# A change to a kernel

A Trainium2 kernel in raw Bass. Each change is traced through the code before it is run; then its result is given, and at the end why.

## The inputs

From the reference program:

~~~python
kernel_name = 'mk_perceiver_d1_seqx_r4_82c844'
~~~

The reference program's inputs, by name, type and shape:

~~~text
x: float32 [1, 256, 512]
ctx_2048: float32 [1, 4096, 512]
L0_xattn_Wq: float32 [512, 512]
L0_xattn_bq: float32 [512]
L0_xattn_Wkv: float32 [512, 1024]
L0_xattn_bkv: float32 [1024]
L0_xattn_Wp: float32 [512, 512]
L0_xattn_bp: float32 [512]
L0_attn_W_D_Q: float32 [512, 384]
L0_attn_W_U_Q: float32 [384, 2048]
L0_attn_W_Q_R: float32 [384, 1024]
L0_attn_W_D_KV: float32 [512, 128]
L0_attn_W_U_K: float32 [128, 2048]
L0_attn_W_K_R: float32 [512, 1024]
L0_attn_W_U_V: float32 [128, 2048]
L0_attn_W_O: float32 [2048, 512]
L0_ffn_w_gate: float32 [2048, 512]
L0_ffn_w_up: float32 [2048, 512]
L0_ffn_w_down: float32 [512, 2048]
~~~

## The kernel

This version passes the check below. Parts that the changes do not touch are left out, as marked.

~~~python
from contextlib import ExitStack
import math
import numpy as np
import concourse.bass as bass
from concourse import mybir
F32 = mybir.dt.float32
BF16 = mybir.dt.bfloat16
F16 = mybir.dt.float16
I32 = mybir.dt.int32
ALU = mybir.AluOpType
ACT = mybir.ActivationFunctionType
AX = mybir.AxisListType.X
P = 128
D = 512
N = 256
QT = N // P
M = 4096
KC = D // P
H, HD = 16, 32
G = 4
HG = H // G
TOK = 512
STEPS = M // TOK
SLOTS = 2 * HG
UNITS = H * QT
SCW = 1024
NCH = M // SCW
MAGIC = 12582912.0
EPS = 1e-5
F16_TOP = 16384.0
K_DVE = 3
TINY = 1e-30
LN255 = math.log(255.0)
BY_DVE = (0,)
NH, DH, DR = 16, 128, 64
DCQ, DCV = 384, 128
QC = DCQ // P
I = 2048
IB = I // P
def build(nc, x, ctxT, wkv, bkvT, wq, bq, wp, bp, wdq, wuq, wqr, wdkv, wuk, wkr, wuv, wo,
          wg, wu, wd, ident, identb, rotate, cosT, sinT, had, out):
    with ExitStack() as es:
        sk_dram = nc.dram_tensor("key_scales", [G, P, P], F32).ap()
        ARENA = 208896 // 4
        arena = es.enter_context(nc.sbuf_tensor("arena", [P, ARENA], F32))
        top = [0]
        def at(off, shape, dt=F32):
            n = int(np.prod(shape)) * (2 if dt in (BF16, F16) else 4)
            ap = arena[:, off // 4:(off + n) // 4]
            if dt != F32:
                ap = ap.bitcast(dt)
            if len(shape) == 2:
                ap = ap.rearrange("p (a b) -> p a b", a=shape[0])
            elif len(shape) == 3:
                ap = ap.rearrange("p (a b c) -> p a b c", a=shape[0], b=shape[1])
            return ap
        def place(nbytes):
            off = top[0]
            top[0] += (nbytes + 31) // 32 * 32
            assert top[0] <= ARENA * 4, top[0]
            return off
# ... lines 62 to 75 left out
        EXTENTS = 2 + STEPS + 2 * (G - 1)
        def small(shape, dt=F32, name=[0]):
            name[0] += 1
            return es.enter_context(nc.sbuf_tensor(f"small{name[0]}", [P] + shape, dt))
# ... lines 80 to 124 left out
        ebias = small([2])
        rsum = small([UNITS, 2])
        rtot = small([UNITS])
        rinv = small([UNITS])
        ps = es.enter_context(nc.psum_tensor("ps", [P, 8, 512], F32))
        def sem(name):
            return es.enter_context(nc.semaphore(name))
        ld_ctx = [sem(f"ld_ctx{j}") for j in range(STEPS)]
        ld_wkv = [sem("ld_wk"), sem("ld_wv")]
        xm, xr_, xs, xhi, xlo, xlu, xlp = (sem(n) for n in (
            "absmax_done", "absmax_spread", "split_scale", "high_parts", "low_parts", "scaled_by_pool",
            "low_parts_by_pool"))
        ld_x, ld_wq, ld_const, ld_bq = sem("ld_x"), sem("ld_wq"), sem("ld_const"), sem("ld_bq")
# ... lines 138 to 163 left out
        WCH = 2048
# ... lines 165 to 214 left out
        MEAN_AT = (0, 6, 12)
        BF = 92
# ... lines 217 to 232 left out
        def rope_after(n):
            r = n - (UQ0 - 1)
            return r if 0 <= r < NROPE else None
        def rope_raw(r):
            return JOBS[KR0 + r][0]
        def butterflies(eng, t, cols, mark, done):
            for stage in range(4):
                src, dst = tt[stage % 2], tt[(stage + 1) % 2]
                a, b = (m[:, t, :].rearrange("p (n two m w) -> p n two m w", two=2, m=1 << stage, w=P)
                        for m in (src, dst))
                eng.tensor_tensor(b[:, :, 0, :, cols], a[:, :, 0, :, cols], a[:, :, 1, :, cols],
                                  ALU.add).then_inc(mark, 1)
                eng.tensor_tensor(b[:, :, 1, :, cols], a[:, :, 0, :, cols], a[:, :, 1, :, cols],
                                  ALU.subtract).then_inc(mark, 1)
                eng.wait_ge(mark, 8 * t + 2 * stage + 2)
            eng.sem_inc(done, 1)
        def pairs(dst, w, src, kc, blocks):
            return [(dst[:, b:b + 2, :], [(lambda k, m=m: w(k, m), src, kc) for m in (b, b + 1)])
                    for b in range(0, blocks, 2)]
# ... lines 252 to 269 left out
        JOBS = jobs()
        NJ = len(JOBS)
        KR0, QR0, UK0, UQ0, V0 = 2, 6, 10, 18, 26
        NROPE = NH // 2
        need_w = {0: ["dq"], 1: ["dkv"], KR0: ["kr"], QR0: ["qr"], UK0: ["uk"], UQ0: ["uq"], V0: ["uv"]}
        block = es.enter_context(nc.Block())
        SLOT_END = UNITS + 3
        V_LAG = 3
        PRE = STEPS + V_LAG
        def tasks(s):
            g = (s + SLOTS) // SLOTS
            i = (s + SLOTS) % SLOTS
            return [(g, 2 * i), (g, 2 * i + 1)] if g < G else []
        def skb_half(h, half):
            return 2 * h + half
        def weights_extent(g, v):
            return v if g == 0 else STEPS + 2 * g + v
        def ctx_extent(j):
            return 2 + j
        def extent(e):
            if 2 <= e < 2 + STEPS:
                tok = slice((e - 2) * TOK, (e - 1) * TOK)
                return stage[(e - 2) % len(stage)], [part[:, :, tok] for part in ctx16]
            return wstage[e % 2], w16[e % 2]
        def weights_due(s):
            g, i = (s + SLOTS) // SLOTS, (s + SLOTS) % SLOTS
            if i == SLOTS // 2 - 2 and 1 <= g < G:
                return weights_extent(g, 1)
            if i == SLOTS - 2 and g + 1 < G:
                return weights_extent(g + 1, 0)
            return None
        @block.sync
        def _(sp):
# ... lines 303 to 360 left out
        def proj_bank(n):
            return 4 if STEPS <= n < 2 * STEPS else 7
        def turn_bank(n):
            return 3 if n < STEPS and n % 2 else 5
        def p_bank(u, q):
            return 5 if u >= UNITS - SLOTS and q % 2 else 4
        @block.tensor
        def _(pe):
            pe.wait_ge(ld_const, 48)
            read = {}
            def free(bank):
                if bank in read:
                    pe.wait_ge(*read[bank])
            def turn_latents():
                for t in range(QT):
                    pe.wait_ge(s_xn, t + 1)
                    for k in range(KC):
                        last = pe.transpose(ps[:, t, k * P:(k + 1) * P], xn[:, t, k * P:(k + 1) * P], id32[:, :])
                    last.then_inc(s_xnT, 1)
            def project_queries(t):
                pe.wait_ge(ld_wq, 16)
                pe.wait_ge(s_xnTe, QT)
                for k in range(KC):
                    last = pe.matmul(ps[:, t, :], xnT[:, k, t * P:(t + 1) * P], wq_sb[:, k, :],
                                     start=(k == 0), stop=(k == KC - 1))
                last.then_inc(s_q, 1)
            def turn_queries():
                pe.wait_ge(s_qb, QT)
                pe.wait_ge(xs, ctx_extent(STEPS))
                for t in range(QT):
                    for g in range(G):
                        last = pe.transpose(ps[:, 2, :].bitcast(BF16)[:, (t * G + g) * P:(t * G + g + 1) * P],
                                            qb[:, t, g * P:(g + 1) * P], idb[:, :])
                last.then_inc(s_qT, 1)
            def project(g, t, ks):
                v, j = t // STEPS, t % STEPS
                n = g * 2 * STEPS + t
                bank = proj_bank(n)
                if ks[0] == 0:
                    if g == 0 and not v:
                        pe.wait_ge(xlo, ctx_extent(j) + 1)
                        pe.wait_ge(xlp, j + 1)
                    if j == 0 and g:
                        pe.wait_ge(xlo, weights_extent(g, v) + 1)
                    free(bank)
                tok = slice(j * TOK, (j + 1) * TOK)
                for k in ks:
                    for i, (wpart, cpart) in enumerate(((0, 0), (0, 1), (1, 0))):
                        last = pe.matmul(ps[:, bank, :], w16[v][wpart][:, k, :], ctx16[cpart][:, k, tok],
                                         start=(k == 0 and i == 0), stop=(k == KC - 1 and i == 2))
                if ks[-1] == KC - 1:
                    last.then_inc(vproj if v else kproj, 1)
                    read[bank] = (vevac if v else kevac, g * STEPS + j + 1)
            def spread_max(e):
                if e is None:
                    return
                pe.wait_ge(xm, e + 1)
                if e < 2 + STEPS:
                    if e:
                        pe.wait_ge(xs, e)
                    dst = ps[:, 2, 0:P]
                else:
                    free(6)
                    dst = ps[:, 6, 0:P]
                    read[6] = (xs, e + 1)
                pe.matmul(dst, xmax[:, e:e + 1].broadcast_to([P, P]), id32[:, :], start=True,
                          stop=True).then_inc(xr_, 1)
            def spread_ctx(j):
                if j < STEPS:
                    spread_max(ctx_extent(j))
            def turn_keys(g, j):
                if not 0 <= j < STEPS:
                    return
                n = g * STEPS + j
                bank = turn_bank(n)
                pe.wait_ge(kevac, n + 1)
                free(bank)
                for b in range(4):
                    last = pe.transpose(ps[:, bank, b * P:(b + 1) * P], k32[:, n % 2, b * P:(b + 1) * P], id32[:, :])
                last.then_inc(kx, 1)
                read[bank] = (kxu, n + 1)
            def turn_back(g, j):
                if not 0 <= j < STEPS:
                    return
                free(6)
                n = g * STEPS + j
                pe.wait_ge(kbr, n + 1)
                for b in range(4):
                    last = pe.transpose(ps[:, 6, :].bitcast(BF16)[:, b * P:(b + 1) * P],
                                        kb[:, n % 2, b * P:(b + 1) * P], idb[:, :])
                last.then_inc(kbt, 1)
                read[6] = (kbe, n + 1)
            def turn_scales(g, t):
                if t == STEPS + 3:
                    free(6)
                    pe.wait_ge(kxu, (g + 1) * STEPS)
                    pe.transpose(ps[:, 6, 0:P], skall[:, :], id32[:, :]).then_inc(skt, 1)
                    read[6] = (sktE, g + 1)
            def scores(u, c):
                h, t = u // QT, u % QT
                g, r = h // HG, 32 * (h % HG)
                n = u * NCH + c
                if u == 0 and c == 0:
                    pe.wait_ge(s_qTe, 1)
                if n >= 2:
                    pe.wait_ge(scu, n - 1)
                elif n == 1:
                    free(3)
                if c == 0:
                    pe.wait_ge(kbe, (g + 1) * STEPS)
                for b in range(2):
                    last = pe.matmul(ps[:, 2 * (n % 2) + b, :], qT[r:r + HD, g, t * P:(t + 1) * P],
                                     kT[r:r + HD, g % 2, c * SCW + b * 512:c * SCW + (b + 1) * 512],
                                     start=True, stop=True)
                last.then_inc(scs, 1)
            def turn_p(u, q):
                if q % 2 == 0:
                    pe.wait_ge(pr, 2 * u + q // 2 + 1)
                bank = p_bank(u, q)
                free(bank)
                for b in range(8):
                    last = pe.transpose(ps[:, bank, :].bitcast(BF16)[:, b * P:(b + 1) * P],
                                        p_int[:, (8 * q + b) * P:(8 * q + b + 1) * P], idb[:, :])
                last.then_inc(tp, 1)
                read[bank] = (tdve, u + 1) if q in BY_DVE else (tact, 3 * u + q)
            def values(u):
                h = u // QT
                g, r = h // HG, 32 * (h % HG)
                free(6)
                pe.wait_ge(tdve, u + 1)
                pe.wait_ge(tact, 3 * u + 3)
                pe.wait_ge(vst, NCH * (g + 1))
                for b in range(32):
                    last = pe.matmul(ps[:, 6, 0:HD], pT[:, b, :], vI[:, g % 2, b, r:r + HD],
                                     start=(b == 0), stop=(b == 31))
                last.then_inc(pv, 1)
                read[6] = (pvu, u + 1)
            def turn_values(g, c):
                free(6)
                pe.wait_ge(vint, NCH * g + c + 1)
                for b in range(8):
                    last = pe.transpose(ps[:, 6, :].bitcast(BF16)[:, b * P:(b + 1) * P],
                                        vb[:, c % 2, b * P:(b + 1) * P], idb[:, :])
                last.then_inc(vtr, 1)
                read[6] = (vst, NCH * g + c + 1)
            spread_max(0)
            turn_latents()
            spread_max(1)
            project_queries(0)
            spread_max(ctx_extent(0))
            project_queries(1)
            for i in range(PRE):
                spread_ctx(i + 1)
                turn_keys(0, i - 1)
                if i < STEPS:
                    project(0, i, range(KC))
                turn_back(0, i - 2)
                if i >= V_LAG:
                    project(0, STEPS + i - V_LAG, range(KC))
                if i == STEPS + 1:
                    turn_scales(0, STEPS + 3)
            turn_queries()
            spread_max(weights_extent(1, 0))
            for s in range(SLOT_END):
                todo = tasks(s)
                now = 0 <= s < UNITS
                late = 0 <= s - 2 < UNITS
                if todo:
                    (g, t0), (_, t1) = todo
                    turn_keys(g, t0 - 1)
                if now:
                    scores(s, 0)
                if 0 <= s - 3 < UNITS:
                    values(s - 3)
                if todo:
                    project(g, t0, [0])
                if late:
                    turn_p(s - 2, 0)
                if todo:
                    project(g, t0, [1])
                if now:
                    scores(s, 1)
                if todo:
                    project(g, t0, [2, 3])
                if late:
                    turn_p(s - 2, 1)
                if now and s % SLOTS < 2:
                    turn_values(s // SLOTS, 2 * (s % SLOTS))
                if todo:
                    turn_back(g, t0 - 2)
                    turn_scales(g, t0)
                if now:
                    scores(s, 2)
                if todo:
                    project(g, t1, [0])
                if late:
                    turn_p(s - 2, 2)
                if todo:
                    turn_keys(g, t0)
                if now:
                    scores(s, 3)
                if todo:
                    spread_max(weights_due(s - 1))
                    project(g, t1, [1])
                if todo:
                    project(g, t1, [2, 3])
                if late:
                    turn_p(s - 2, 3)
                if todo:
                    turn_back(g, t0 - 1)
                    turn_scales(g, t1)
                if now and s % SLOTS < 2:
                    turn_values(s // SLOTS, 2 * (s % SLOTS) + 1)
            for t in range(QT):
                pe.wait_ge(pvu, UNITS)
                for g in range(G):
                    last = pe.transpose(ps[:, t, g * P:(g + 1) * P], o_all[:, t, g * P:(g + 1) * P], id32[:, :])
                last.then_inc(oxt, 1)
            pe.wait_ge(wpp, G)
            for t in range(QT):
                pe.wait_ge(oxe, t + 1)
                for g in range(G):
                    last = pe.matmul(ps[:, 2 + t, :], oTx[:, g, t * P:(t + 1) * P], wp_sb[:, g, :],
                                     start=(g == 0), stop=(g == G - 1))
                last.then_inc(oxp, 1)
            for t in range(QT):
                pe.wait_ge(s_xn, QT + t + 1)
                for k in range(KC):
                    last = pe.transpose(ps[:, 4 + t, k * P:(k + 1) * P], xn2[:, t, k * P:(k + 1) * P], id32[:, :])
                last.then_inc(s_xnT, 1)
            pe.wait_ge(s_xnTe, 2 * QT)
            pe.wait_ge(ld_rope, 48)
            for n, (dst, products) in enumerate(JOBS):
                for name in need_w.get(n, []):
                    pe.wait_ge(ld_a[name], 16)
                if n == QR0:
                    pe.wait_ge(pja, 1)
                    pe.wait_ge(pjd, 1)
                if n >= 6:
                    pe.wait_ge(pjd if n % 2 else pja, (n - 6) // 2 + 1)
                width = 512 // len(products)
                for b, (lhs, rhs, kc) in enumerate(products):
                    for k in range(kc):
                        last = pe.matmul(ps[:, n % 6, b * width:(b + 1) * width], lhs(k), rhs(k),
                                         start=(k == 0), stop=(k == kc - 1))
                last.then_inc(pj, 1)
                r = rope_after(n)
                if r is not None:
                    pe.wait_ge(pjd if r % 2 else pja, (KR0 + r) // 2 + 1)
                    if r >= 2:
                        pe.wait_ge(rpu, r - 1)
                    for b in range(2):
                        last = pe.matmul(ps[:, 6 + r % 2, b * N:(b + 1) * N], rot_sb, rope_raw(r)[:, b, :],
                                         start=True, stop=True)
                    last.then_inc(rp, 1)
            pe.wait_ge(pja, NJ // 2)
            pe.wait_ge(pjd, NJ // 2)
            def scores2(h):
                if h == 0:
                    pe.wait_ge(rpu, NROPE)
                if h >= 2:
                    pe.wait_ge(ex2, h - 1)
                a = DR * (h % 2)
                for t in range(QT):
                    o = ps[:, h % 2, t * N:(t + 1) * N]
                    q = slice(t * P, (t + 1) * P)
                    pe.matmul(o, qbT[:, h, q], kbT[:, h, :], start=True, stop=False)
                    last = pe.matmul(o, qrT[a:a + DR, h // 2, q], krT[a:a + DR, h // 2, :], start=False, stop=True)
                last.then_inc(sc2, 1)
            def turn2(h):
                pe.wait_ge(pn2, h + 1)
                if h >= 2:
                    pe.wait_ge(pe2, h - 1)
                for kt in range(QT):
                    for t in range(QT):
                        last = pe.transpose(ps[:, 2 + h % 2, kt * N + t * P:kt * N + (t + 1) * P],
                                            e2[:, h % 2, t, kt * P:(kt + 1) * P], id32[:, :])
                last.then_inc(pt2, 1)
            def values2(h):
                pe.wait_ge(pe2, h + 1)
                if h >= 2:
                    pe.wait_ge(as2, h - 1)
                for kt in range(QT):
                    last = pe.matmul(ps[:, 4 + h % 2, 0:N], v2[:, kt, h * DH:(h + 1) * DH], pT2[:, h % 2, kt, :],
                                     start=(kt == 0), stop=(kt == QT - 1))
                if h in MEAN_AT:
                    a = MEAN_AT.index(h)
                    pe.wait_ge(wgs, 4 * (a + 1))
                    pe.wait_ge(ones_s, 1)
                    last = pe.matmul(ps[:, 4, N:N + 4], ones, wsum[:, 4 * a:4 * a + 4], start=True, stop=True)
                last.then_inc(av2, 1)
            def project2(h):
                pe.wait_ge(as2, h + 1)
                if h == 0:
                    pe.wait_ge(ld_wo, 16)
                for t in range(QT):
                    pe.matmul(ps[:, 6 + t, :], oT2[:, h, t * P:(t + 1) * P], wo_sb[:, h, :],
                              start=(h == 0), stop=(h == NH - 1)).then_inc(wo2, 1)
# ... lines 659 to 685 left out
            def hadamard(n):
                pe.wait_ge(ue, n + 1)
                if n >= 2:
                    pe.wait_ge(ye, n - 1)
                for b in range(4):
                    last = pe.matmul(ps[:, 6 + n % 2, b * P:(b + 1) * P], uT[:, n % 2, b, :], had_sb,
                                     start=True, stop=True)
                last.then_inc(hp, 1)
            def down(t):
                pe.wait_ge(tie, 2 * t + 2)
                if t == 0:
                    pe.wait_ge(wdr, 4)
                for b in range(IB):
                    last = pe.matmul(ps[:, 2 + t, :], tiT[:, b, t * P:(t + 1) * P],
                                     wdb[b // 4][:, (b % 4) * D:(b % 4 + 1) * D], start=(b == 0), stop=(b == IB - 1))
                last.then_inc(dn, 1)
            def turn_ti(t):
                for half in range(2):
                    pe.wait_ge(tis, 2 * t + half + 1)
                    if t:
                        pe.wait_ge(tie, half + 1)
                    for b in range(8):
                        last = pe.transpose(ps[:, half, :].bitcast(BF16)[:, b * P:(b + 1) * P],
                                            ti[:, t, (8 * half + b) * P:(8 * half + b + 1) * P], idb[:, :])
                    last.then_inc(tit, 1)
# ... lines 711 to 728 left out
        def _(dve):
            linked = [0]
            def link(ins):
                linked[0] += 1
                ins.then_inc(chain, 1)
                dve.wait_ge(chain, linked[0])
            def round_to(dst, src, mark):
                dve.tensor_scalar(dst, src, MAGIC, -MAGIC, ALU.add, ALU.add).then_inc(mark, 1)
            def layernorm(src, dst, n):
                for t in range(QT):
                    link(dve.bn_stats(stats[:, t, :], src[:, t, :]))
                    link(dve.bn_aggr(mv[:, t, :], stats[:, t, :]))
                dve.tensor_scalar(rstd[:, :], mv[:, :, 1], EPS, None, ALU.add).then_inc(s_var, 1)
                dve.wait_ge(s_std, n + 1)
                link(dve.reciprocal(rstd[:, :], rstd[:, :]))
                for t in range(QT):
                    dve.tensor_scalar(dst[:, t, :], src[:, t, :], mv[:, t, 0:1], rstd[:, t:t + 1],
                                      ALU.subtract, ALU.mult).then_inc(s_xn, 1)
            def round_queries():
                dve.wait_ge(ld_bq, 16)
                for t in range(QT):
                    hs = slice(t * H, (t + 1) * H)
                    dve.wait_ge(s_q, t + 1)
                    link(dve.tensor_tensor(q32[:, t, :], ps[:, t, :], bq_sb, ALU.add))
                    link(dve.tensor_scalar(q32[:, t, :], q32[:, t, :], HD ** -0.5, None, ALU.mult))
                    heads = q32[:, t, :].rearrange("p (h d) -> p h d", h=H)
                    link(dve.tensor_reduce(qmax[:, hs], heads, AX, ALU.max, apply_absolute_value=True))
                    link(dve.tensor_scalar(sq[:, hs], qmax[:, hs], 1.0 / 127.0, 1e-8, ALU.mult, ALU.max))
                    link(dve.reciprocal(qinv[:, hs], sq[:, hs]))
                    link(dve.tensor_scalar(nsq[:, hs], sq[:, hs], -1.0, None, ALU.mult))
                    link(dve.tensor_tensor(heads, heads, qinv[:, hs].unsqueeze(2).broadcast_to([P, H, HD]),
                                           ALU.mult))
                    round_to(qb[:, t, :], q32[:, t, :], s_qb)
            def turned_keys(n):
                return ps[:, turn_bank(n), :].rearrange("p (a d) -> p a d", d=HD)
            def scale_place(j):
                return skall[:, :].rearrange("p (h t) -> p t h", h=HG)[:, 4 * j:4 * j + 4, :]
            def key_max(g, j):
                if not 0 <= j < STEPS:
                    return
                n = g * STEPS + j
                dve.wait_ge(kx, n + 1)
                if j == 0 and g:
                    dve.wait_ge(skt, g)
                dve.tensor_reduce(scale_place(j), turned_keys(n), AX, ALU.max,
                                  apply_absolute_value=True).then_inc(kmax, 1)
            def key_scale(g, j):
                if not 0 <= j < STEPS:
                    return
                dve.wait_ge(kmax, g * STEPS + j + 1)
                dve.tensor_scalar(scale_place(j), scale_place(j), 1.0 / 127.0, 1e-8, ALU.mult,
                                  ALU.max).then_inc(kscale, 1)
            def key_inverse(g, j):
                if not 0 <= j < STEPS:
                    return
                dve.wait_ge(kscale, g * STEPS + j + 1)
                dve.reciprocal(kinv[:, :].rearrange("p (t h) -> p t h", t=4), scale_place(j)).then_inc(kinvs, 1)
            def key_units(g, j):
                if not 0 <= j < STEPS:
                    return
                n = g * STEPS + j
                dve.wait_ge(kinvs, n + 1)
                dve.tensor_tensor(k32[:, n % 2, :].rearrange("p (a d) -> p a d", d=HD), turned_keys(n),
                                  kinv[:, :].unsqueeze(2).broadcast_to([P, H, HD]), ALU.mult).then_inc(kxu, 1)
            def max_values(g, j):
                if not 0 <= j < STEPS:
                    return
                dve.wait_ge(vevac, g * STEPS + j + 1)
                dve.tensor_reduce(vmax[:, j:j + 1], v32[:, j * TOK:(j + 1) * TOK], AX, ALU.max,
                                  apply_absolute_value=True).then_inc(vabs, 1)
                if j == STEPS - 1:
                    dve.wait_ge(vabs, STEPS * (g + 1))
                    link(dve.tensor_reduce(sv[:, g:g + 1], vmax[:, :], AX, ALU.max))
                    link(dve.tensor_scalar(sv[:, g:g + 1], sv[:, g:g + 1], 1.0 / 127.0, 1e-8, ALU.mult, ALU.max))
                    dve.reciprocal(vinv[:, g:g + 1], sv[:, g:g + 1]).then_inc(vscale, 1)
            def scale_scores(u, c):
                h, n = u // QT, u * NCH + c
                half = skb_half(h, c // 2)
                dve.wait_ge(ld_skb[half % 3], 16 * (half // 3 + 1))
                dve.wait_ge(scs, n + 1)
                if c == 0 and u >= 2:
                    dve.wait_ge(pr, 2 * (u - 1))
                if c == 0 and u < 2:
                    dve.wait_ge(s_qT, 1)
                a = (c % 2) * SCW
                dve.tensor_tensor_reduce(
                    sc[:, u % 2, c * SCW:(c + 1) * SCW],
                    ps[:, 2 * (n % 2):2 * (n % 2) + 2, :].rearrange("p a b -> p (a b)"),
                    skb[:, half % 3, a:a + SCW], 1.0, -3.0e38, ALU.mult, ALU.max,
                    smax[:, u % 2, c:c + 1]).then_inc(scu, 1)
            def score_max(u):
                dve.wait_ge(scu, (u + 1) * NCH)
                dve.tensor_reduce(mfin[:, u % 2:u % 2 + 1], smax[:, u % 2, :], AX, ALU.max).then_inc(mf, 1)
            def exp_bias(u):
                i = (u % QT) * H + u // QT
                dve.wait_ge(mf, u + 1)
                if u >= 2:
                    dve.wait_ge(ex, 2 * (u - 1))
                dve.tensor_scalar(ebias[:, u % 2:u % 2 + 1], mfin[:, u % 2:u % 2 + 1], nsq[:, i:i + 1], LN255,
                                  ALU.mult, ALU.add).then_inc(eb, 1)
            def exp_sum(u):
                dve.tensor_tensor(rtot[:, u:u + 1], rsum[:, u, 0:1], rsum[:, u, 1:2], ALU.add).then_inc(rt, 1)
            def out_scale(u):
                dve.wait_ge(rt, u + 1)
                dve.reciprocal(rinv[:, u:u + 1], rtot[:, u:u + 1]).then_inc(ri, 1)
            def round_p(u, half):
                dve.wait_ge(ex, 2 * u + half + 1)
                if u:
                    dve.wait_ge(tp, 4 * (u - 1) + 2 * half + 2)
                part = slice(half * M // 2, (half + 1) * M // 2)
                round_to(p_int[:, part], sc[:, u % 2, part], pr)
            def store_pT(u, q):
                n = 4 * u + q
                dve.wait_ge(tp, n + 1)
                if u:
                    dve.wait_ge(pv, u)
                dve.tensor_copy(pT[:, 8 * q:8 * q + 8, :].rearrange("p a b -> p (a b)").bitcast(I32),
                                ps[:, p_bank(u, q), :].bitcast(I32)).then_inc(tdve, 1)
            def store_out(u):
                h, t = u // QT, u % QT
                dve.wait_ge(ri, u + 1)
                dve.wait_ge(pv, u + 1)
                dve.tensor_scalar(o_all[:, t, h * HD:(h + 1) * HD], ps[:, 6, 0:HD], rinv[:, u:u + 1], None,
                                  ALU.mult).then_inc(pvu, 1)
            def absmax(e):
                if 2 <= e < 2 + STEPS:
                    dve.wait_ge(ld_ctx[e - 2], 16)
                elif e < 2:
                    dve.wait_ge(ld_wkv[e], 16)
                else:
                    dve.wait_ge(ld_wkv[e % 2], 16 * ((e - STEPS) // 2 + 1))
                dve.tensor_reduce(xmax[:, e:e + 1], extent(e)[0].rearrange("p a b -> p (a b)"), AX, ALU.max,
                                  apply_absolute_value=True).then_inc(xm, 1)
            def split_scale(e):
                src = ps[:, 2 if e < 2 + STEPS else 6, 0:P]
                dve.wait_ge(xr_, e + 1)
                link(dve.tensor_reduce(xunit[:, e:e + 1], src, AX, ALU.max))
                link(dve.tensor_scalar(xunit[:, e:e + 1], xunit[:, e:e + 1], TINY, 1.0 / F16_TOP, ALU.max, ALU.mult))
                ins = dve.reciprocal(xscale[:, e:e + 1], xunit[:, e:e + 1])
                if 2 <= e < 2 + STEPS:
                    ins = dve.tensor_scalar(unscale[:, 0:2, e - 2], xunit[:, 0:2], xunit[:, e:e + 1], None, ALU.mult)
                elif e >= 2:
                    row = (e - STEPS) % 4
                    ins = dve.tensor_scalar(unscale[:, row, :], xunit[:, 2:2 + STEPS], xunit[:, e:e + 1], None, ALU.mult)
                ins.then_inc(xs, 1)
            def low_part(e):
                src, (high, low) = extent(e)
                ks = slice(0, K_DVE if 2 <= e < 2 + STEPS else KC)
                dve.wait_ge(xhi, e + 1)
                dve.scalar_tensor_tensor(low[:, ks], src[:, ks], xscale[:, e:e + 1], high[:, ks], ALU.mult,
                                         ALU.subtract).then_inc(xlo, 1)
            def split_ctx(j):
                if j < STEPS:
                    split_scale(ctx_extent(j))
                    if j + 1 < STEPS:
                        absmax(ctx_extent(j + 1))
                    low_part(ctx_extent(j))
            absmax(0)
            absmax(1)
            dve.wait_ge(ld_x, 16)
            layernorm(x_sb, xn, 0)
            split_scale(0)
            absmax(ctx_extent(0))
            split_scale(1)
            split_ctx(0)
            low_part(0)
            low_part(1)
            for i in range(PRE + 1):
                split_ctx(i + 1)
                for part in (key_max, key_scale, key_inverse, key_units):
                    part(0, i - 1)
                if i == STEPS:
                    round_queries()
                max_values(0, i - V_LAG - 1)
                if i == PRE - 1:
                    absmax(weights_extent(1, 0))
            split_scale(weights_extent(1, 0))
            low_part(weights_extent(1, 0))
            for s in range(SLOT_END):
                todo = tasks(s)
                now = 0 <= s < UNITS
                late = 0 <= s - 2 < UNITS
                g, t0 = todo[0] if todo else (0, 99)
                key_max(g, t0 - 1)
                if now:
                    scale_scores(s, 0)
                key_scale(g, t0 - 1)
                if 0 <= s - 3 < UNITS:
                    store_out(s - 3)
                if late:
                    store_pT(s - 2, 0)
                key_inverse(g, t0 - 1)
                if now:
                    scale_scores(s, 1)
                key_units(g, t0 - 1)
                max_values(g, t0 - 1 - STEPS)
                if weights_due(s - 1) is not None:
                    split_scale(weights_due(s - 1))
                if now:
                    scale_scores(s, 2)
                key_max(g, t0)
                if now:
                    scale_scores(s, 3)
                key_scale(g, t0)
                if now:
                    score_max(s)
                key_inverse(g, t0)
                if now:
                    exp_bias(s)
                key_units(g, t0)
                if weights_due(s - 1) is not None:
                    low_part(weights_due(s - 1))
                if weights_due(s) is not None:
                    absmax(weights_due(s))
                if 0 <= s - 1 < UNITS:
                    round_p(s - 1, 0)
                    round_p(s - 1, 1)
                    exp_sum(s - 1)
                    out_scale(s - 1)
                max_values(g, t0 - STEPS)
                if t0 == 2 * STEPS - 2:
                    max_values(g, STEPS - 1)
            dve.wait_ge(ld_wp, 32)
            dve.wait_ge(ld_xr, 16)
            for g in range(G):
                dve.tensor_scalar(wp_sb[:, g, :], wp_sb[:, g, :], sv[:, g:g + 1], None, ALU.mult).then_inc(wpp, 1)
            for t in range(QT):
                link(dve.tensor_tensor(xr[:, t, :], xr[:, t, :], bp_sb, ALU.add))
            for t in range(QT):
                dve.wait_ge(oxp, t + 1)
                link(dve.tensor_tensor(x1[:, t, :], ps[:, 2 + t, :], xr[:, t, :], ALU.add))
            layernorm(x1, xn2, 1)
            dve.memset(ones, 1.0).then_inc(ones_s, 1)
            def rope(r):
                raw = rope_raw(r)
                dve.wait_ge(rp, r + 1)
                link(dve.tensor_tensor(rtmp, ps[:, 6 + r % 2, :].rearrange("p (a b) -> p a b", a=2),
                                       sin_sb.unsqueeze(1).broadcast_to([P, 2, N]), ALU.mult))
                link(dve.tensor_tensor(raw, raw, cos_sb.unsqueeze(1).broadcast_to([P, 2, N]), ALU.mult))
                link(dve.tensor_tensor(raw, raw, rtmp, ALU.add))
                dve.sem_inc(rpu, 1)
            for n in range(NJ):
                dst, products = JOBS[n]
                if n % 2:
                    dve.wait_ge(pj, n + 1)
                    if len(products) == 2:
                        dve.tensor_copy(dst, ps[:, n % 6, :].rearrange("p (a b) -> p a b", a=2)).then_inc(pjd, 1)
                    else:
                        dve.tensor_copy(dst, ps[:, n % 6, :]).then_inc(pjd, 1)
                if n == UQ0 - 1:
                    dve.wait_ge(ld_rope, 48)
                if rope_after(n) is not None:
                    rope(rope_after(n))
            def ternary(i):
                c, step = i // 3, i % 3
                a, k = c // KC, c % KC
                w = (wg32, wu32)[a][:, k, :]
                if i:
                    dve.wait_ge(tern, i)
                if i % 12 == 0:
                    dve.wait_ge(wgs, 4 * (a + 1))
                if step == 0:
                    dve.tensor_scalar(w, w, winv[:, a:a + 1], MAGIC, ALU.mult, ALU.add).then_inc(tern, 1)
                elif step == 1:
                    dve.tensor_scalar(w, w, MAGIC + 1.0, MAGIC - 1.0, ALU.min, ALU.max).then_inc(tern, 1)
                else:
                    dve.tensor_scalar((wgb, wub)[a][k], w, -MAGIC, None, ALU.add).then_inc(tern, 1)
            def mean_of(a, total):
                link(dve.tensor_scalar(wmean[:, a:a + 1], total, 1.0 / (I * D), EPS, ALU.mult, ALU.max))
                link(dve.reciprocal(winv[:, a:a + 1], wmean[:, a:a + 1]))
            for i in range(NH + 3):
                h = i - 1
                if 0 <= h < NH:
                    dve.wait_ge(ex2, h + 1)
                    link(dve.reciprocal(sum2[:, h % 2, :], sum2[:, h % 2, :]))
                    for t in range(QT):
                        ins = dve.tensor_scalar(e2[:, h % 2, t, :], e2[:, h % 2, t, :], sum2[:, h % 2, t:t + 1],
                                                None, ALU.mult)
                    ins.then_inc(pn2, 1)
                if i < NH:
                    dve.wait_ge(sc2, i + 1)
                    if i >= 2:
                        dve.wait_ge(ex2, i - 1)
                    link(dve.tensor_reduce(nmax2[:, i % 2, :], ps[:, i % 2, :].rearrange("p (t k) -> p t k", t=QT),
                                           AX, ALU.max))
                    dve.tensor_scalar(nmax2[:, i % 2, :], nmax2[:, i % 2, :], -DH ** -0.5, None,
                                      ALU.mult).then_inc(nb2, 1)
                if 3 <= i < 15:
                    ternary(2 * (i - 3))
                h = i - 2
                if 0 <= h < NH:
                    dve.wait_ge(av2, h + 1)
                    if h in MEAN_AT:
# ... lines 1022 to 1033 left out
            def scales_of(c):
                link(dve.tensor_scalar(amax[:, c], amax[:, c], EPS, 1.0 / 128.0, ALU.max, ALU.mult))
                link(dve.reciprocal(ascale[:, c], amax[:, c]))
            def to_units(src, t):
                return dve.tensor_scalar(src, src, ascale[:, t:t + 1], MAGIC, ALU.mult, ALU.add)
            def clip(dst, src):
                return dve.tensor_scalar(dst, src, MAGIC + 127.0, -MAGIC, ALU.min, ALU.add)
# ... lines 1041 to 1055 left out
            for a in range(2):
                ins = dve.tensor_scalar(deq[:, a, :], amax[:, :], wmean[:, a:a + 1], None, ALU.mult)
            link(ins)
            dve.sem_inc(wum, 1)
            def gated(n):
                t, c = n // 4, n % 4
                dve.wait_ge(ga, n + 1)
                dve.scalar_tensor_tensor(tt[0][:, t, c * 512:(c + 1) * 512], ps[:, 4 + n % 4, :],
                                         deq[:, 1, t:t + 1], sil[:, n % 4, :], ALU.mult, ALU.mult).then_inc(gd, 1)
# ... lines 1065 to 1069 left out
            for t in range(QT):
# ... lines 1071 to 1074 left out
                for half in range(2):
                    part = slice(half * I // 2, (half + 1) * I // 2)
                    clip(ti[:, t, part], y_sb[:, t, part]).then_inc(tis, 1)
                link(dve.tensor_scalar(deq[:, 2, t:t + 1], amax[:, t:t + 1], wmean[:, 2:3], None, ALU.mult))
            for t in range(QT):
                dve.wait_ge(dn, t + 1)
# ... lines 1081 to 1083 left out
        def _(pool):
            def low_part(j):
                e = ctx_extent(j)
                src, high, low = (m[:, K_DVE:] for m in (extent(e)[0], *extent(e)[1]))
                pool.wait_ge(xhi, e + 1)
                pool.tensor_scalar(src, src, xscale[:, e:e + 1], 0.0, ALU.mult, ALU.add).then_inc(xlu, 1)
                pool.wait_ge(xlu, j + 1)
                pool.tensor_tensor(low, src, high, ALU.subtract).then_inc(xlp, 1)
            def round_keys(g, j):
                if not 0 <= j < STEPS:
                    return
                n = g * STEPS + j
                k = k32[:, n % 2, :]
                pool.wait_ge(kxu, n + 1)
                pool.tensor_scalar(k, k, 1.0, MAGIC, ALU.mult, ALU.add).then_inc(kunit, 1)
                pool.wait_ge(kunit, n + 1)
                if n >= 2:
                    pool.wait_ge(kbt, n - 1)
                pool.tensor_scalar(kb[:, n % 2, :], k, 1.0, -MAGIC, ALU.mult, ALU.add).then_inc(kbr, 1)
            def round_values(g, c):
                n = NCH * g + c
                v = v32[:, c * SCW:(c + 1) * SCW]
                pool.wait_ge(vscale, g + 1)
                pool.tensor_scalar(v, v, vinv[:, g:g + 1], MAGIC, ALU.mult, ALU.add).then_inc(vunit, 1)
                pool.wait_ge(vunit, n + 1)
                if c == 0 and g + 1 < G:
                    pool.wait_ge(xlo, weights_extent(g + 1, 0) + 1)
                if n >= 2:
                    pool.wait_ge(vtr, n - 1)
                pool.tensor_scalar(vb[:, c % 2, :], v, 1.0, -MAGIC, ALU.mult, ALU.add).then_inc(vint, 1)
# ... lines 1114 to 1117 left out
            for s in range(SLOT_END):
                todo = tasks(s)
                if 0 <= s < UNITS and s % SLOTS == 0:
                    for c in range(3):
                        round_values(s // SLOTS, c)
                if todo:
                    round_keys(todo[0][0], todo[0][1] - 1)
                    round_keys(todo[0][0], todo[0][1])
                if 0 <= s < UNITS and s % SLOTS == 0:
                    round_values(s // SLOTS, 3)
            pool.wait_ge(wdsc, 1)
# ... lines 1129 to 1134 left out
                    pool.tensor_scalar(wdb[k - 1], wd32[k - 1], 1.0, -MAGIC, ALU.mult, ALU.add).then_inc(wdr, 1)
            for t in range(QT):
                pool.wait_ge(gd, 4 * t + 4)
                butterflies(pool, t, slice(BF, P), bfp, fwp)
        @block.scalar
        def _(act):
            def std(n):
                act.wait_ge(s_var, n + 1)
                act.activation(rstd[:, :], rstd[:, :], ACT.Sqrt).then_inc(s_std, 1)
            def store_latents():
                for t in range(QT):
                    act.wait_ge(s_xnT, t + 1)
                    act.activation(xnT[:, :, t * P:(t + 1) * P], ps[:, t, :].rearrange("p (k a) -> p k a", k=KC),
                                   ACT.Copy).then_inc(s_xnTe, 1)
            def store_queries():
                act.wait_ge(s_qT, 1)
                act.activation(qT.rearrange("p g (t a) -> p g t a", t=QT),
                               ps[:, 2, :].bitcast(BF16).rearrange("p (t g a) -> p g t a", t=QT, g=G),
                               ACT.Copy).then_inc(s_qTe, 1)
            def store_projection(g, t):
                j = t % STEPS
                n = g * STEPS + j
                bank = proj_bank(g * 2 * STEPS + t)
                if t < STEPS:
                    act.wait_ge(kproj, n + 1)
                    if n >= 2:
                        act.wait_ge(kbr, n - 1)
                    act.activation(k32[:, n % 2, :], ps[:, bank, :], ACT.Identity,
                                   scale=unscale[:, 2 * (g % 2), j:j + 1], bias=bkv_sb[:, g:g + 1]).then_inc(kevac, 1)
                else:
                    act.wait_ge(vproj, n + 1)
                    if g and j == 0:
                        act.wait_ge(vint, NCH * g)
                    act.activation(v32[:, j * TOK:(j + 1) * TOK], ps[:, bank, :], ACT.Identity,
                                   scale=unscale[:, 2 * (g % 2) + 1, j:j + 1],
                                   bias=bkv_sb[:, G + g:G + g + 1]).then_inc(vevac, 1)
            def store_keys(g, t):
                if 2 <= t <= STEPS + 1:
                    act.wait_ge(kbt, g * STEPS + t - 1)
                    if g >= 2 and t == 2:
                        act.wait_ge(scs, NCH * SLOTS * (g - 1))
                    act.activation(kT[:, g % 2, (t - 2) * TOK:(t - 1) * TOK],
                                   ps[:, 6, :].bitcast(BF16)[:, 0:TOK], ACT.Copy).then_inc(kbe, 1)
                if t == STEPS + 3:
                    act.wait_ge(skt, g + 1)
                    if g:
                        act.wait_ge(st_sk, 16 * g)
                    act.activation(skT[:, :], ps[:, 6, 0:P], ACT.Copy).then_inc(sktE, 1)
            def exponentials(u, half):
                i = (u % QT) * H + u // QT
                act.wait_ge(eb, u + 1)
                part = sc[:, u % 2, half * (M // 2):(half + 1) * (M // 2)]
                act.activation(part, part, ACT.Exp, bias=ebias[:, u % 2:u % 2 + 1],
                               scale=sq[:, i:i + 1], accum_out=rsum[:, u, half:half + 1]).then_inc(ex, 1)
            def store_pT(u, q):
                act.wait_ge(tp, 4 * u + q + 1)
                if u:
                    act.wait_ge(pv, u)
                act.activation(pT[:, 8 * q:8 * q + 8, :].rearrange("p a b -> p (a b)"),
                               ps[:, p_bank(u, q), :].bitcast(BF16), ACT.Copy).then_inc(tact, 1)
            def store_values(g, c):
                act.wait_ge(vtr, NCH * g + c + 1)
                if g >= 2 and c == 0:
                    act.wait_ge(pv, SLOTS * (g - 1))
                act.activation(vI[:, g % 2, 8 * c:8 * c + 8, :].rearrange("p a b -> p (a b)"),
                               ps[:, 6, :].bitcast(BF16), ACT.Copy).then_inc(vst, 1)
            def high_part(e):
                src, (high, low) = extent(e)
                act.wait_ge(xs, e + 1)
                act.activation(high, src, ACT.Copy, scale=xscale[:, e:e + 1]).then_inc(xhi, 1)
            def high_ctx(j):
                if j < STEPS:
                    high_part(ctx_extent(j))
            std(0)
            store_latents()
            for e in (0, 1, ctx_extent(0)):
                high_part(e)
            for i in range(PRE):
                high_ctx(i + 1)
                if i < STEPS:
                    store_projection(0, i)
                if i <= STEPS + 1:
                    store_keys(0, i)
                if i >= V_LAG:
                    store_projection(0, STEPS + i - V_LAG)
                if i == STEPS + 1:
                    store_keys(0, STEPS + 3)
            store_queries()
            high_part(weights_extent(1, 0))
            for s in range(SLOT_END):
                todo = tasks(s)
                now = 0 <= s < UNITS
                late = 0 <= s - 2 < UNITS
                if 0 <= s - 1 < UNITS:
                    exponentials(s - 1, 0)
                if todo:
                    store_projection(*todo[0])
                if late:
                    store_pT(s - 2, 1)
                if 0 <= s - 1 < UNITS:
                    exponentials(s - 1, 1)
                if now and s % SLOTS < 2:
                    store_values(s // SLOTS, 2 * (s % SLOTS))
                if todo:
                    store_keys(*todo[0])
                if late:
                    store_pT(s - 2, 2)
                if weights_due(s - 1) is not None:
                    high_part(weights_due(s - 1))
                if todo:
                    store_projection(*todo[1])
                if late:
                    store_pT(s - 2, 3)
                if todo:
                    store_keys(*todo[1])
                if now and s % SLOTS < 2:
                    store_values(s // SLOTS, 2 * (s % SLOTS) + 1)
            act.wait_ge(scu, UNITS * NCH)
            act.dma_start(xr, x.rearrange("(t p) d -> p t d", p=P)).then_inc(ld_xr, 16)
            act.dma_start(wp_sb, wp).then_inc(ld_wp, 16)
            act.dma_start(bp_sb, bp.partition_broadcast(P)).then_inc(ld_wp, 16)
            act.dma_start(cos_sb, cosT).then_inc(ld_rope, 16)
            act.dma_start(sin_sb, sinT).then_inc(ld_rope, 16)
            act.wait_ge(pr, 2 * UNITS)
            act.dma_start(rot_sb, rotate).then_inc(ld_rope, 16)
            act.dma_start(had_sb, had).then_inc(ld_const, 16)
            for t in range(QT):
                act.wait_ge(oxt, t + 1)
                act.activation(oTx[:, :, t * P:(t + 1) * P], ps[:, t, :].rearrange("p (k a) -> p k a", k=G),
                               ACT.Copy).then_inc(oxe, 1)
            std(1)
            for t in range(QT):
                act.wait_ge(s_xnT, QT + t + 1)
                act.activation(xnT2[:, :, t * P:(t + 1) * P], ps[:, 4 + t, :].rearrange("p (k a) -> p k a", k=KC),
                               ACT.Copy).then_inc(s_xnTe, 1)
            def abs_sum(w, column):
                if column:
                    act.wait_ge(wgs, column)
                act.activation(junk, w, ACT.Abs, accum_out=wsum[:, column:column + 1]).then_inc(wgs, 1)
            for n in range(0, NJ, 2):
                dst, products = JOBS[n]
                act.wait_ge(pj, n + 1)
                if len(products) == 2:
                    act.activation(dst, ps[:, n % 6, :].rearrange("p (a b) -> p a b", a=2), ACT.Copy).then_inc(pja, 1)
                else:
                    act.activation(dst, ps[:, n % 6, :], ACT.Copy).then_inc(pja, 1)
                if n in (V0 - 2, V0):
                    act.wait_ge(ld_g, 16)
                    abs_sum(wg32[:, (n - V0 + 2) // 2, :], (n - V0 + 2) // 2)
            for i in range(NH + 1):
                if i < NH:
                    act.wait_ge(nb2, i + 1)
                    if i >= 2:
                        act.wait_ge(pt2, i - 1)
                    for t in range(QT):
                        ins = act.activation(e2[:, i % 2, t, :], ps[:, i % 2, t * N:(t + 1) * N], ACT.Exp,
                                             bias=nmax2[:, i % 2, t:t + 1], scale=DH ** -0.5,
                                             accum_out=sum2[:, i % 2, t:t + 1])
                    ins.then_inc(ex2, 1)
                h = i - 1
                if h >= 0:
                    act.wait_ge(pt2, h + 1)
                    if h >= 2:
                        act.wait_ge(av2, h - 1)
                    act.activation(pT2[:, h % 2, :, :], ps[:, 2 + h % 2, :].rearrange("p (a b) -> p a b", a=QT),
                                   ACT.Copy).then_inc(pe2, 1)
                if i < 2:
                    abs_sum(wg32[:, 2 + i, :], 2 + i)
                elif 3 <= i < 7:
                    act.wait_ge(ld_u, 16)
                    abs_sum(wu32[:, i - 3, :], KC + i - 3)
                elif 10 <= i < 14:
                    act.wait_ge(ld_d[i - 10], 16)
                    abs_sum(wd32[i - 10], 2 * KC + i - 10)
            std(2)
            for t in range(QT):
                act.wait_ge(xit, t + 1)
                act.activation(xiT[:, :, t * P:(t + 1) * P],
                               ps[:, 4 + t, :].bitcast(BF16)[:, 0:D].rearrange("p (k a) -> p k a", k=KC),
                               ACT.Copy).then_inc(xie, 1)
            act.wait_ge(wum, 1)
            for n in range(QT * 4):
                act.wait_ge(gp, n + 1)
                if n >= 4:
                    act.wait_ge(gd, n - 3)
                act.activation(sil[:, n % 4, :], ps[:, n % 4, :], ACT.Silu,
                               scale=deq[:, 0, n // 4:n // 4 + 1]).then_inc(ga, 1)
            def store_y(n):
                act.wait_ge(hp, n + 1)
                act.activation(y_sb[:, n // 4, (n % 4) * 512:(n % 4 + 1) * 512], ps[:, 6 + n % 2, :], ACT.Copy,
                               scale=I ** -0.5).then_inc(ye, 1)
            for n in range(8):
                act.wait_ge(ut, n + 1)
                if n >= 2:
                    act.wait_ge(hp, n - 1)
                act.activation(uT[:, n % 2, :, :], ps[:, 4 + n % 2, :].rearrange("p (a b) -> p a b", a=4),
# ... lines 1331 to 1340 left out
def constants():
    f = np.float32
    inv = (1.0 / f(10000.0) ** (np.arange(0, DR, 2, dtype=f) / f(DR))).astype(f)
    ang = np.arange(N, dtype=f)[:, None] * inv[None, :]
    cos = np.concatenate([np.cos(ang)] * 4, -1).astype(f).T
    sin = np.concatenate([np.sin(ang)] * 4, -1).astype(f).T
# ... lines 1347 to 1357 left out
def kernel(x, ctx_2048, L0_xattn_Wq, L0_xattn_bq, L0_xattn_Wkv, L0_xattn_bkv, L0_xattn_Wp, L0_xattn_bp,
# ... lines 1359 to 1363 left out
    def rows(w):
        w = np.asarray(w)
        return np.ascontiguousarray(w.reshape(-1, P, w.shape[-1]).transpose(1, 0, 2))
# ... lines 1367 to 1380 left out
    for name, a in arrays.items():
        a = np.ascontiguousarray(a)
        fed["in_" + name] = a
        ins[name] = nc.dram_tensor("in_" + name, a.shape, mybir.dt.from_np(a.dtype), kind="ExternalInput").ap()
    out = nc.dram_tensor("out_y", (N, D), F32, kind="ExternalOutput").ap()
# ... lines 1386 to 1389 left out
~~~

## The check

Each version is built for the chip and then run in the instruction-level simulator with its race detector on. The run must end, and the outputs must be finite and agree with the reference within bounds. A version can fail by a data race, a semaphore race, a deadlock, NaN or inf, wrong values, a read of memory that it has not written, or a refusal by the build. The simulator fills memory that was never written with NaN and refuses most reads of bytes that still belong to an earlier tile.

## Change 1, to the kernel above

~~~diff
--- before.py
+++ after.py
@@ -530,6 +530,7 @@
                     turn_keys(g, t0 - 1)
                 if now:
                     scores(s, 0)
+                spread_max(weights_due(s - 1))
                 if 0 <= s - 3 < UNITS:
                     values(s - 3)
                 if todo:
@@ -560,7 +561,6 @@
                 if now:
                     scores(s, 3)
                 if todo:
-                    spread_max(weights_due(s - 1))
                     project(g, t1, [1])
                 if todo:
                     project(g, t1, [2, 3])
@@ -912,6 +912,8 @@
                 key_max(g, t0 - 1)
                 if now:
                     scale_scores(s, 0)
+                if weights_due(s - 1) is not None:
+                    split_scale(weights_due(s - 1))
                 key_scale(g, t0 - 1)
                 if 0 <= s - 3 < UNITS:
                     store_out(s - 3)
@@ -922,8 +924,6 @@
                     scale_scores(s, 1)
                 key_units(g, t0 - 1)
                 max_values(g, t0 - 1 - STEPS)
-                if weights_due(s - 1) is not None:
-                    split_scale(weights_due(s - 1))
                 if now:
                     scale_scores(s, 2)
                 key_max(g, t0)
@@ -1227,12 +1227,11 @@
                 late = 0 <= s - 2 < UNITS
                 if 0 <= s - 1 < UNITS:
                     exponentials(s - 1, 0)
+                    exponentials(s - 1, 1)
                 if todo:
                     store_projection(*todo[0])
                 if late:
                     store_pT(s - 2, 1)
-                if 0 <= s - 1 < UNITS:
-                    exponentials(s - 1, 1)
                 if now and s % SLOTS < 2:
                     store_values(s // SLOTS, 2 * (s % SLOTS))
                 if todo:
~~~

### Trace

1. Hunks in order.
- PE: `spread_max(weights_due(s - 1))` is added right after `scores(s, 0)`, before `values(s - 3)`. It touches bank 6, `xmax`, `read[6]`, and semaphores `xm`, `xr_`, `xs`.
- PE: the old call after `scores(s, 3)`, under `if todo`, is removed.
- DVE: `split_scale(weights_due(s - 1))` is added right after `scale_scores(s, 0)`. It touches bank 6, `xunit`, `xscale`, `unscale`, `xr_`, `xs`.
- DVE: the old call after `max_values(g, t0 - 1 - STEPS)` is removed.
- ACT: `exponentials(s - 1, 1)` moves ahead of `store_projection(*todo[0])` and `store_pT(s - 2, 1)`. It touches `sc`, `rsum`, `ex`.

2. When is a weight extent due? STEPS = 8, SLOTS = 8, UNITS = 32. In slot s, g = s//8 + 1 and t0 = 2·(s%8). `weights_due(s)` fires at i = 2 with g < 4 (s = 2, 10, 18; e = 11, 13, 15) and at i = 6 with g + 1 < 4 (s = 6, 14; e = 12, 14). The moved calls therefore act in slots 3, 7, 11, 15, 19. All are below 24, where `todo` is non-empty, so losing the `if todo` guard adds no call; `None` returns at once. The increments of `xr_` and `xs` keep their order 11 to 15.

3. Can the early `spread_max` deadlock? In slot 3, e = 11, PE runs `pe.wait_ge(xm, 12)`. DVE issues `absmax(11)` late in slot 2. Everything before it on DVE needs only PE work of slot 2 or earlier, such as `scs` and `kx`. The load behind `ld_wkv` is issued in the sync block, which is left out.

4. `free(6)` before the spread. In slot 3 the last holder is `turn_back(1, 3)` of slot 2, so `read[6] = (kbe, 12)`. ACT meets it with `store_keys(1, 5)` at the end of its slot 2, which waits on `kbt` 12 from that same `turn_back`. In slot 7, t0 − 1 of slot 6 is 11, outside the range. The last holder is `values(3)`, read by `store_out(3)` in DVE slot 6, since `turn_scales` fires at t = 11 in slot 5. No cycle forms.

5. The release of bank 6. The spread sets `read[6] = (xs, e + 1)`, and `values(s - 3)` begins with `free(6)`, so it waits for `xs` ≥ 12 in slot 3. DVE order in slot 3 is `key_max(1, 5)` (PE `turn_keys(1, 5)`, issued first), `scale_scores(3, 0)` (PE `scores(3, 0)`, issued before the spread), then `split_scale(11)` waiting on `xr_` 12. All are met ahead of `values(0)`. `store_out(0)` follows on DVE and waits on `pv` 1. The read of `ps[:, 6, 0:P]` is linked before the instruction that increments `xs`, so bank 6 is guarded both ways.

6. Does the earlier write of `unscale` meet an ACT reader? The row is `(e - STEPS) % 4`: 3, 0, 1, 2, 3 for e = 11 to 15. ACT reads row `2*(g%2)` for keys and one higher for values.
- e = 12, slot 7, row 0: last read by group 0 keys in the prologue.
- e = 13, slot 11, row 1: last read by group 0 values in the prologue.
- e = 14, slot 15, row 2: last read by group 1 keys in slots 0 to 3.
- e = 15, slot 19, row 3: last read by group 1 values in slots 4 to 7.
Each write waits on `xr_`, behind PE waits on ACT increments (`kevac`, `kbe`, `tact`) issued slots after those reads. Group g − 1 uses the other parity, so no live row is hit. The next readers come via `xs` → `xhi` → `xlo` → `project` → `kproj` or `vproj`.

7. Does `high_part(e)` now overwrite `w16` too early? It has not moved on ACT, but `xs` arrives sooner. Formerly `xs` implied PE had passed `scores(s, 3)`. For e = 11, `w16[1]` was last read by group 0 value projections in the prologue. For e = 12 in slot 7, `w16[0]` was last read by group 1 key projections t = 6, 7 in slot 3, and ACT waited on `kproj` for them there. For e = 13 in slot 11, `w16[1]` was last read in slot 7, with `vproj` waited on. The projections running in the same slot use the other half: slot 3 keys against e odd, slot 7 values against e even. That closes it.

8. The ACT move. Both halves wait on `eb` ≥ u + 1, set in DVE slot s − 1 after `score_max`, which waits on `scu` for all four chunks. The halves of `sc` and the `rsum` columns are disjoint, and `ex` still counts 2u + 1, 2u + 2 in order. The moved call adds no wait. `store_projection` and `store_pT` are only delayed; their `kproj`, `tp`, `pv` waits are unchanged. `exp_sum` still follows `round_p(u, 1)`, which waits on `ex`.

9. Neighbours on DVE: `key_scale` keeps its `kmax` wait, and `split_scale` uses `link` within itself. The `reciprocal` into `xscale` precedes the `xs` increment by one instruction, unaltered by the diff. No shape, operand or allocation changes.

10. Weighing. The riskiest new access is the spread into bank 6 just ahead of `values(s - 3)`. It is closed by `free(6)` before it and by `read[6] = (xs, e + 1)` after it, with `split_scale` placed ahead of `store_out` so the wait can be met. The remaining doubt is the unseen weight loads in the sync block. The forecast is a pass.

Verdict before the run: it passes the check (chance of passing: 86 in 100).

### Result

The version passed the check.

## Why change 1 passed

A near version deadlocked:

~~~text
DeadlockException: Deadlock detected!
simulate(): machine quiescent with 7 timeline(s) still parked — deadlock:
  Core 0: DVE waits for PE, PE waits for DVE.
  Core 0: DVE is stuck at I-5626 (TensorScalarPtr, kernel.py:851): pv_psum (Sem168) is 0 and must be >= 1. PE I-877 (Matmult, kernel.py:494) would add 1, but comes 33 instructions after I-844, where PE is stuck; 31 more instructions would add to it.
  Core 0: PE is stuck at I-844 (EventSemaphore, just before kernel.py:494): split_scale (Sem112) is 11 and must be >= 12. DVE I-5643 (TensorScalarPtr, kernel.py:872) would add 1, but comes 11 instructions after I-5626, where DVE is stuck; 4 more instructions would add to it.
[cut]
~~~

From that version to this one:

~~~diff
--- before.py
+++ after.py
@@ -913,4 +913,6 @@
                 if now:
                     scale_scores(s, 0)
+                if weights_due(s - 1) is not None:
+                    split_scale(weights_due(s - 1))
                 key_scale(g, t0 - 1)
                 if 0 <= s - 3 < UNITS:
@@ -923,6 +925,4 @@
                 key_units(g, t0 - 1)
                 max_values(g, t0 - 1 - STEPS)
-                if weights_due(s - 1) is not None:
-                    split_scale(weights_due(s - 1))
                 if now:
                     scale_scores(s, 2)
~~~

The weakest place is PSUM bank 6. The moved `spread_max` sets `read[6] = (xs, e + 1)`, and `values(s - 3)` opens with `free(6)`. In slot 3, where `weights_due(2)` gives e = 11, PE therefore needs `xs` ≥ 12 before the matmuls that increment `pv`. The rule comes from the code: an engine stopped at a `wait_ge` never reaches its later increments, so DVE must raise `xs` before it waits on `pv`. The line that keeps this right is `split_scale(weights_due(s - 1))` placed directly after `scale_scores(s, 0)`, ahead of `store_out(s - 3)` and its `dve.wait_ge(pv, u + 1)`. Its own wait on `xr_` is met by the spread, which PE issues before `values`.

The near version left `split_scale` behind `max_values(g, t0 - 1 - STEPS)`. Its message shows the cycle: PE stuck at I-844 with `split_scale` (`xs`) at 11, needing 12, and DVE stuck at I-5626 with `pv_psum` at 0, needing 1, which matches `store_out(0)`. The increment PE needs, I-5643, comes 11 instructions after I-5626. The "4 more instructions" match e = 12 to 15. In the original kernel the spread came after `values`, so the `values` call of the same slot did not wait on that `xs`. A chip run of this version was not run.

The trace in hindsight. Step 5 decided it: it found the `xs` ≥ 12 wait in front of `values(0)` and placed `split_scale(11)` ahead of `store_out(0)`, the exact pair in the near version's message. Recounted: e = 11, 13, 15 at s = 2, 10, 18 and e = 12, 14 at s = 6, 14; `kbe` and `kbt` 12 in step 4; rows 3, 0, 1, 2, 3 in step 6. Step 3 rested on the left-out sync block for `ld_wkv`, and step 7 on the left-out `w16` placement. The pass settles those doubts for the simulator only.

To carry over. When a PSUM write that records a release wait (`read[bank] = ...`) moves earlier on PE, find the next `free(bank)` on PE and check that the releasing increment stands, on its own engine, ahead of every wait for PE work issued after that `free`.
